# A change to a kernel

A Trainium2 kernel in Tile for eight cores. Each change is traced through the code before it is run; then its result is given, and at the end why.

## The inputs

From the reference program:

~~~python
kernel_name = 'mk_audio_tower_d1_tok_audfeat1024_r4_9bf7d6'
~~~

The reference program's inputs, by name, type and shape, before any split over the cores:

~~~text
x: bfloat16 [16, 256, 256]
L0_tok_W: bfloat16 [512, 256]
L0_tok_b: bfloat16 [256]
L0_attn_Wq: bfloat16 [1024, 256]
L0_attn_Wk: bfloat16 [1024, 256]
L0_attn_Wv: bfloat16 [1024, 256]
L0_attn_Wo: bfloat16 [256, 1024]
L0_attn_bo: bfloat16 [256]
L0_ffn_router_w: bfloat16 [256, 8]
L0_ffn_w1: bfloat16 [8, 256, 256]
L0_ffn_w2: bfloat16 [8, 256, 256]
L0_ffn_shared_gate_up: bfloat16 [256, 512]
L0_ffn_shared_down: bfloat16 [256, 256]
L0_ffn_shared_gate_w: bfloat16 [256, 1]
~~~

## The kernel

This version passes the check below.

~~~python
import contextlib
import concourse.bass as bass
from concourse import mybir
from concourse.libnrt import PhysicalAddress, get_dma_mask_from_physical, logical_to_physical_core_id
from concourse.masks import make_identity
F32 = mybir.dt.float32
BF16 = mybir.dt.bfloat16
U32 = mybir.dt.uint32
I32 = mybir.dt.int32
ACT = mybir.ActivationFunctionType
ALU = mybir.AluOpType
ET = mybir.EngineType
AX = mybir.AxisListType
P = 128
def input_shard_spec():
    return {"x": (("core_a", "core_b", "hbm"), None, None)}
def kernel(tc, ins, outs):
    nc = tc.nc
    out = outs[0]
    x = ins["x"]
    with contextlib.ExitStack() as st:
        cp = st.enter_context(tc.sbuf_pool(name="const", bufs=1))
        wk = st.enter_context(tc.sbuf_pool(name="work", bufs=3))
        dr = st.enter_context(tc.tile_pool(name="dr", bufs=1, space=bass.MemoryType.DRAM))
        pS = st.enter_context(tc.psum_pool(name="psS", bufs=2))
        pM = st.enter_context(tc.psum_pool(name="psM", bufs=4))
        xT = cp.tile([P, 2, 512], BF16, name="xT")
        tw = cp.tile([P, 4, 256], BF16, name="tw")
        tb = cp.tile([P, 256], BF16, name="tb")
        nc.sync.dma_start_transpose(out=xT[:, :, 0:256], in_=x[0])
        twr = ins["L0_tok_W"].rearrange("(k p) e -> p k e", p=P)
        nc.scalar.dma_start(out=tw[:, 2:4], in_=twr[:, 2:4])
        nc.scalar.dma_start(out=tb[:], in_=ins["L0_tok_b"][None, :].to_broadcast([P, 256]))
        nc.sync.dma_start(out=tw[:, 0:2], in_=twr[:, 0:2])
        nc.sync.dma_start_transpose(out=xT[:, :, 256:512], in_=x[1])
        wT = {w: cp.tile([P, 2, 1024], BF16, name=w + "T") for w in ("Wq", "Wk", "Wv")}
        woT = cp.tile([P, 8, 256], BF16, name="woT")
        for hf in range(2):
            for w in ("Wq", "Wk", "Wv"):
                nc.sync.dma_start_transpose(out=wT[w][:, :, 512 * hf:512 * hf + 512], in_=ins["L0_attn_" + w][512 * hf:512 * hf + 512, :])
        bo = cp.tile([P, 256], BF16, name="bo")
        nc.sync.dma_start(out=bo[:], in_=ins["L0_attn_bo"][None, :].to_broadcast([P, 256]))
        nc.sync.dma_start_transpose(out=woT[:], in_=ins["L0_attn_Wo"][:, :])
        rw = cp.tile([P, 2, 9], BF16, name="rw")
        nc.sync.dma_start(out=rw[:, :, 0:8], in_=ins["L0_ffn_router_w"].rearrange("(k p) e -> p k e", p=P))
        nc.sync.dma_start(out=rw[:, :, 8:9], in_=ins["L0_ffn_shared_gate_w"].rearrange("(k p) e -> p k e", p=P))
        w1 = cp.tile([P, 8, 2, 256], BF16, name="w1")
        w2 = cp.tile([P, 8, 2, 256], BF16, name="w2")
        for hf in range(2):
            sl = slice(4 * hf, 4 * hf + 4)
            nc.sync.dma_start(out=w1[:, sl], in_=ins["L0_ffn_w1"][sl].rearrange("e (k p) f -> p e k f", p=P))
            nc.sync.dma_start(out=w2[:, sl], in_=ins["L0_ffn_w2"][sl].rearrange("e (k p) f -> p e k f", p=P))
        sgu = cp.tile([P, 2, 512], BF16, name="sgu")
        nc.sync.dma_start(out=sgu[:], in_=ins["L0_ffn_shared_gate_up"].rearrange("(k p) f -> p k f", p=P))
        sd = cp.tile([P, 2, 256], BF16, name="sd")
        nc.sync.dma_start(out=sd[:], in_=ins["L0_ffn_shared_down"].rearrange("(k p) f -> p k f", p=P))
        warm = cp.tile([P, 512], BF16, name="warm")
        nc.vector.memset(warm[:], 0.0)
        ones = cp.tile([P, 1], BF16, name="ones")
        nc.vector.memset(ones[:], 1.0)
        tiny = cp.tile([P, 1], BF16, name="tiny")
        nhalf = cp.tile([P, 2], F32, name="nhalf")
        nc.vector.memset(nhalf[:], -0.5)
        keep = cp.tile([P, 1], F32, name="keep")
        nc.vector.memset(keep[:], 1.0)
        nc.vector.memset(keep[0:1, :], 0.0)
        ident = cp.tile([P, P], BF16, name="ident")
        make_identity(nc, ident[:])
        iota = cp.tile([P, 8], F32, name="iota")
        for e in range(8):
            nc.gpsimd.memset(iota[:, e:e + 1], float(e))
        V = cp.tile([P, 4, 16, 65], BF16, name="V")
        nc.gpsimd.memset(V[:, :, :, 64:65], 1.0)
        for t in (0, 2):
            nc.gpsimd.memset(V[0:1, t, :, 64:65], 0.0)
        combb = cp.tile([P, 2, 9, 2], BF16, name="combb")
        recv = cp.tile([P, 7, 4, 256], BF16, name="recv")
        def mm(o, l, r, s, e, **kw):
            return nc.tensor.matmul(o, l, r, start=s, stop=e, **kw)
        h = cp.tile([P, 4, 256], F32, name="h")
        hb = cp.tile([P, 4, 256], F32, name="hb")
        h2 = cp.tile([P, 4, 256], F32, name="h2")
        xnT = cp.tile([P, 2, 512], BF16, name="xnT")
        xn2T = cp.tile([P, 2, 512], BF16, name="xn2T")
        oS = cp.tile([P, 4, 1024], BF16, name="oS")
        oT = cp.tile([P, 8, 512], BF16, name="oT")
        den = cp.tile([P, 2, 8, 2, 2], F32, name="den")
        cb = cp.tile([P, 2, 9, 256], BF16, name="cb")
        mine = cp.tile([P, 4, 256], BF16, name="mine")
        def warmup(n):
            pw = pM.tile([P, 512], F32, name="pw", tag="m")
            for _ in range(n):
                mm(pw[:], warm[:, 0:P], warm[:], True, True)
        def token_proj(b, between=None):
            pr = pM.tile([P, 256], F32, name="pr", tag="m")
            for k in range(2):
                mm(pr[:], xT[:, k, b * 256:b * 256 + 1].to_broadcast([P, P]), tw[:, 2 + k, :], k == 0, k == 1)
            if between:
                between()
            rb = wk.tile([P, 256], BF16, name="rb", bufs=2)
            nc.vector.tensor_tensor(rb[:], pr[:], tb[:], op=ALU.add)
            pp = [pM.tile([P, 256], F32, name="pp", tag="m") for j in range(2)]
            for j in range(2):
                t = 2 * b + j
                for k in range(2):
                    mm(pp[j][:], xT[:, k, t * P:(t + 1) * P], tw[:, k, :], k == 0, False)
            for j in range(2):
                mm(pp[j][:], ident[:], rb[:], False, True)
                nc.scalar.activation(h[:, 2 * b + j, :], pp[j][:], ACT.Gelu)
        lnst = {}
        def bn(src, key, b, js=(0, 1)):
            if (key, b) not in lnst:
                lnst[key, b] = wk.tile([P, 2, 6], F32, name="stt")
            for j in js:
                nc.vector.bn_stats(lnst[key, b][:, j, :], src[:, 2 * b + j, :])
        def ln_stats(src, key, b):
            if (key, b) not in lnst:
                bn(src, key, b)
            stt = lnst[key, b]
            mv = wk.tile([P, 2, 2], F32, name="mv")
            ve = wk.tile([P, 2], F32, name="ve")
            rs = wk.tile([P, 2], F32, name="rs")
            for j in range(2):
                nc.vector.bn_aggr(mv[:, j, :], stt[:, j, :])
            nc.vector.tensor_scalar_add(ve[:], mv[:, :, 1], 1e-5)
            nc.gpsimd.tensor_tensor(rs[:], ve[:], nhalf[:], op=ALU.pow)
            lnst[key, b] = mv, rs
        def ln_norm(src, key, b):
            mv, rs = lnst[key, b]
            xn = wk.tile([P, 2, 256], BF16, name="xn")
            for j in range(2):
                nc.vector.tensor_scalar(xn[:, j, :], src[:, 2 * b + j, :], mv[:, j, 0:1], rs[:, j:j + 1], op0=ALU.subtract, op1=ALU.mult)
            lnst[key, b] = xn
        def ln_transpose(dstT, key, b, eng):
            xn = lnst.pop((key, b))
            pt = pM.tile([P, 2, 256], BF16, name="pt", tag="m")
            for j in range(2):
                for k in range(2):
                    nc.tensor.transpose(pt[:, k, j * P:(j + 1) * P], xn[:, j, k * P:(k + 1) * P], ident[:])
            copy(eng, dstT[:, :, b * 256:(b + 1) * 256], pt[:])
        def copy(eng, o, i):
            if eng == "v":
                nc.vector.tensor_copy(o, i)
            else:
                nc.scalar.copy(o, i)
        def v_proj(t, n):
            pv = pM.tile([P, 8, 64], F32, name="pv", tag="m")
            for k in range(2):
                mm(pv[:], xnT[:, k, t * P:(t + 1) * P], wT["Wv"][:, k, n * 512:(n + 1) * 512], k == 0, k == 1)
            dst = V[:, t, 8 * n:8 * n + 8, 0:64]
            if t % 2 == 0:
                nc.scalar.mul(dst, pv[:], keep[:, 0:1])
            else:
                nc.scalar.copy(dst, pv[:])
        qk = {}
        pqs = {}
        def qk_proj(u):
            b, p = divmod(u, 8)
            pq = pM.tile([P, 2, 256], F32, name="pq", tag="m")
            for i, w in enumerate(("Wq", "Wk")):
                for k in range(2):
                    mm(pq[:, i, :], wT[w][:, k, p * P:(p + 1) * P], xnT[:, k, b * 256:(b + 1) * 256], k == 0, k == 1)
            pqs[u] = pq
        def qk_copy(u):
            qk[u] = wk.tile([P, 2, 256], BF16, name="qk", bufs=5)
            pq = pqs.pop(u)
            if u == 0:
                nc.vector.tensor_copy(qk[u][:, 0], pq[:, 0])
                nc.scalar.copy(qk[u][:, 1], pq[:, 1])
            else:
                nc.vector.tensor_copy(qk[u][:], pq[:])
        pe = {}
        def scores(u):
            ps = pS.tile([P, 2, 2, 256], F32, name="ps", tag="s")
            t = qk.pop(u)
            for kt in range(2):
                for hh in range(2):
                    r = slice(64 * hh, 64 * hh + 64)
                    mm(ps[:, hh, kt, :], t[r, 1, kt * P:(kt + 1) * P], t[r, 0, :], True, True)
            pe[u] = wk.tile([P, 2, 2, 256], BF16, name="pe", bufs=3)
            nc.scalar.activation(pe[u][:], ps[:], ACT.Exp, scale=0.125)
        def safe_attention(b):
            toks = slice(b * 256, b * 256 + 256)
            Vf = V[:].rearrange("p t h d -> p t (h d)")
            with tc.For_i(0, 8, 1) as p:
                pq = pM.tile([P, 2, 256], F32, name="pq", tag="m")
                for i, w in enumerate(("Wq", "Wk")):
                    for k in range(2):
                        mm(pq[:, i, :], wT[w][:, k, bass.ds(p * P, P)], xnT[:, k, toks], k == 0, k == 1)
                t = wk.tile([P, 2, 256], BF16, name="qks", bufs=1)
                nc.vector.tensor_copy(t[:], pq[:])
                ps = pS.tile([P, 2, 2, 256], F32, name="ps", tag="s")
                for qt in range(2):
                    for hh in range(2):
                        r = slice(64 * hh, 64 * hh + 64)
                        mm(ps[:, hh, qt, :], t[r, 0, qt * P:(qt + 1) * P], t[r, 1, :], True, True)
                mx = wk.tile([P, 2, 2], F32, name="mx", bufs=1)
                nc.vector.reduce_max(mx[:], ps[:, :, :, 1:256], axis=AX.X)
                nc.vector.tensor_scalar_mul(mx[:], mx[:], -0.125)
                pr = wk.tile([P, 2, 2, 256], BF16, name="prs", bufs=1)
                for hh in range(2):
                    for qt in range(2):
                        nc.scalar.activation(pr[:, hh, qt, :], ps[:, hh, qt, :], ACT.Exp, bias=mx[:, hh, qt:qt + 1], scale=0.125)
                nc.vector.memset(pr[:, :, :, 0:1], 0.0)
                pt = pM.tile([P, 2, 2, 256], BF16, name="ptp", tag="m")
                for hh in range(2):
                    for qt in range(2):
                        for kt in range(2):
                            nc.tensor.transpose(pt[:, hh, kt, qt * P:(qt + 1) * P], pr[:, hh, qt, kt * P:(kt + 1) * P], ident[:])
                pp = wk.tile([P, 2, 2, 256], BF16, name="pps", bufs=1)
                nc.vector.tensor_copy(pp[:], pt[:])
                po = pM.tile([P, 2, 2, 65], F32, name="po", tag="m")
                for qt in range(2):
                    for hh in range(2):
                        for kt in range(2):
                            mm(po[:, qt, hh, :], pp[:, hh, kt, qt * P:(qt + 1) * P], Vf[:, 2 * b + kt, bass.ds(p * 130 + hh * 65, 65)], kt == 0, kt == 1)
                dn = wk.tile([P, 2, 2], F32, name="dns", bufs=1)
                nc.vector.tensor_scalar_add(dn[:], po[:, :, :, 64], 1e-10)
                nc.vector.reciprocal(dn[:], dn[:])
                ob = wk.tile([P, 2, 2, 64], BF16, name="obs", bufs=1)
                nc.vector.tensor_tensor(ob[:], po[:, :, :, 0:64], dn[:].unsqueeze(3).to_broadcast([P, 2, 2, 64]), op=ALU.mult)
                pto = pM.tile([P, 256], BF16, name="pto", tag="m")
                for j in range(2):
                    nc.tensor.transpose(pto[:, j * P:(j + 1) * P], ob[:, j].rearrange("p h d -> p (h d)"), ident[:])
                nc.vector.tensor_copy(oT[:, bass.ds(p, 1), toks].rearrange("p o t -> p (o t)"), pto[:])
        pos = {}
        def attend(u):
            b, p = divmod(u, 8)
            pp = pe.pop(u)
            po = pM.tile([P, 2, 2, 65], F32, name="po", tag="m")
            for qt in range(2):
                for hh in range(2):
                    for kt in range(2):
                        mm(po[:, qt, hh, :], pp[:, hh, kt, qt * P:(qt + 1) * P], V[:, 2 * b + kt, 2 * p + hh, :], kt == 0, kt == 1)
            pos[u] = po
        def attend_den(u):
            b, p = divmod(u, 8)
            nc.vector.tensor_scalar_add(den[:, b, p], pos[u][:, :, :, 64], 1e-10)
        rcs = {}
        def attend_rec(u):
            b, p = divmod(u, 8)
            rcs[u] = wk.tile([P, 2, 2], F32, name="rc")
            nc.vector.reciprocal(rcs[u][:], den[:, b, p])
        def attend_norm(u):
            b, p = divmod(u, 8)
            ov = oS[:, 2 * b:2 * b + 2, p * P:(p + 1) * P].rearrange("p t (h d) -> p t h d", h=2)
            nc.vector.tensor_tensor(ov, pos.pop(u)[:, :, :, 0:64], rcs.pop(u)[:].unsqueeze(3).to_broadcast([P, 2, 2, 64]), op=ALU.mult)
        def o_transpose(u, eng):
            b, p = divmod(u, 8)
            pto = pM.tile([P, 256], BF16, name="pto", tag="m")
            for j in range(2):
                nc.tensor.transpose(pto[:, j * P:(j + 1) * P], oS[:, 2 * b + j, p * P:(p + 1) * P], ident[:])
            copy(eng, oT[:, p, b * 256:(b + 1) * 256], pto[:])
        def wo_proj(b, j):
            py = pM.tile([P, 256], F32, name="py", tag="m")
            t = 2 * b + j
            for p in range(8):
                mm(py[:], oT[:, p, t * P:(t + 1) * P], woT[:, p, :], p == 0, p == 7)
            nc.vector.tensor_tensor(h2[:, t, :], py[:], hb[:, t, :], op=ALU.add)
        rt = {}
        def router_logits(b):
            pl = pM.tile([P, 2, 9], F32, name="pl", tag="m")
            for j in range(2):
                t = 2 * b + j
                for k in range(2):
                    mm(pl[:, j, :], xn2T[:, k, t * P:(t + 1) * P], rw[:, k, :], k == 0, k == 1)
            lg = wk.tile([P, 2, 9], F32, name="lg")
            nc.vector.tensor_copy(lg[:], pl[:])
            rt[b] = [lg]
        def router_top(b):
            lg = rt[b][0]
            top = wk.tile([P, 2, 8], F32, name="top")
            idx = wk.tile([P, 2, 8], U32, name="idx")
            for j in range(2):
                nc.vector.max(out=top[:, j, :], in_=lg[:, j, 0:8])
            for j in range(2):
                nc.vector.max_index(idx[:, j, :], top[:, j, :], lg[:, j, 0:8])
            nc.vector.tensor_tensor(lg[:, :, 0:8], lg[:, :, 0:8], top[:, :, 0:1].to_broadcast([P, 2, 8]), op=ALU.subtract)
            rt[b] = [lg, idx]
        def router_tanh(b):
            lg, idx = rt[b]
            th = wk.tile([P, 2, 9], F32, name="thr")
            nc.scalar.activation(th[:], lg[:], ACT.Tanh, scale=0.5)
            rt[b] = [th, idx]
        def router_mask(b):
            th, idx = rt[b]
            idf = wk.tile([P, 2, 2], F32, name="idf")
            m1 = wk.tile([P, 2, 8], F32, name="m1")
            m2 = wk.tile([P, 2, 8], F32, name="m2")
            rt[b] = [th, m1]
            ib = iota[:].unsqueeze(1).to_broadcast([P, 2, 8])
            nc.vector.tensor_copy(idf[:], idx[:, :, 0:2])
            yield
            nc.vector.tensor_tensor(m1[:], ib, idf[:, :, 0:1].to_broadcast([P, 2, 8]), op=ALU.is_equal)
            nc.vector.tensor_tensor(m2[:], ib, idf[:, :, 1:2].to_broadcast([P, 2, 8]), op=ALU.is_equal)
            yield
            nc.vector.tensor_tensor(m1[:], m1[:], m2[:], op=ALU.add)
        def router_rest(b):
            th, m1 = rt[b]
            ex = wk.tile([P, 2, 8], F32, name="ex")
            sm = wk.tile([P, 2], F32, name="sm")
            rsm = wk.tile([P, 2], F32, name="rsm")
            nc.vector.tensor_scalar(ex[:], th[:, :, 0:8], -1.0, 1.0, op0=ALU.mult, op1=ALU.add)
            yield
            nc.vector.reciprocal(ex[:], ex[:])
            yield
            nc.vector.scalar_tensor_tensor(ex[:], th[:, :, 0:8], 1.0, ex[:], op0=ALU.add, op1=ALU.mult)
            yield
            nc.vector.reduce_sum(sm[:], ex[:], axis=AX.X)
            yield
            nc.vector.tensor_tensor(m1[:], m1[:], ex[:], op=ALU.mult)
            yield
            nc.vector.reciprocal(rsm[:], sm[:])
            yield
            nc.vector.tensor_scalar(combb[:, b, 8, :].unsqueeze(2), th[:, :, 8:9], 0.5, 0.5, op0=ALU.mult, op1=ALU.add)
            yield
            nc.vector.tensor_tensor(combb[:, b, 0:8, :].rearrange("p e j -> p j e"), m1[:], rsm[:].unsqueeze(2).to_broadcast([P, 2, 8]), op=ALU.mult)
        def steps(g, n=99):
            for _ in range(n):
                if next(g, "end") == "end":
                    break
        def router_spread(b):
            cd = dr.tile([18, P], BF16, name="cd%d" % b, tag="cd%d" % b)
            with nc.allow_non_contiguous_dma(reason="2304 combine weights, transposed on their way to DRAM"):
                nc.sync.dma_start(out=cd[:].rearrange("x p -> p x"), in_=combb[:, b].rearrange("p e j -> p (e j)"))
            cf = cd[:].rearrange("(e j) p -> e (j p)", j=2)
            for lo, hi in ((0, 4), (4, 9)):
                nc.sync.dma_start(out=cb[:, b, lo:hi], in_=cf[lo:hi].unsqueeze(0).to_broadcast([P, hi - lo, 256]))
        acc = {}
        pgs = {}
        hss = {}
        def moe_hidden(b, j):
            toks = slice(b * 256, b * 256 + 256)
            ps = pS.tile([P, 2, 2, 256], F32, name="ps", tag="s")
            for i in range(2):
                for f in range(2):
                    for k in range(2):
                        lw = w1[:, 2 * j + i, k, f * P:(f + 1) * P] if j < 4 else sgu[:, k, i * 256 + f * P:i * 256 + (f + 1) * P]
                        mm(ps[:, i, f, :], lw, xn2T[:, k, toks], k == 0, k == 1)
            if (b, j) not in hss:
                hss[b, j] = wk.tile([P, 2, 2, 256], BF16, name="hs", bufs=10)
            hs = hss[b, j]
            n = 2 if j < 4 else 1
            nc.scalar.activation(hs[:, 0:n], ps[:, 0:n], ACT.Silu)
            if j == 4:
                pgs[b] = ps
        def moe_gate(b):
            hs = hss[b, 4]
            nc.vector.tensor_tensor(hs[:, 0], hs[:, 0], pgs.pop(b)[:, 1], op=ALU.mult)
        def moe_scale(b, j, half=None):
            hs = hss[b, j]
            for i in (half,) if half is not None else range(2 if j < 4 else 1):
                nc.vector.tensor_tensor(hs[:, i], hs[:, i], cb[:, b, 2 * j + i:2 * j + i + 1, :].to_broadcast([P, 2, 256]), op=ALU.mult)
        def moe_out(b, j, t, last):
            hs = hss[b, j]
            first = (b, t) not in acc
            if first:
                acc[b, t] = pM.tile([P, 256], F32, name="acc", tag="m")
            n = 2 if j < 4 else 1
            for i in range(n):
                for f in range(2):
                    r2 = w2[:, 2 * j + i, f, :] if j < 4 else sd[:, f, :]
                    mm(acc[b, t][:], hs[:, i, f, t * P:(t + 1) * P], r2, first and i == 0 and f == 0, last and i == n - 1 and f == 1)
        def finish(b, t):
            nc.vector.tensor_tensor(mine[:, 2 * b + t, :], acc[b, t][:], h2[:, 2 * b + t, :], op=ALU.add)
        st.enter_context(tc.manual_schedule(engines={ET.PE, ET.Activation, ET.DVE, ET.Pool, ET.SP}))
        warmup(6)
        token_proj(0)
        bn(h, "a", 0)
        ln_stats(h, "a", 0)
        token_proj(1)
        nc.scalar.activation(tiny[:], ones[:], ACT.Exp)
        warmup(4)
        ln_norm(h, "a", 0)
        ln_transpose(xnT, "a", 0, "v")
        qk_proj(0)
        qk_copy(0)
        v_proj(0, 0)
        bn(h, "a", 1)
        qk_proj(1)
        qk_copy(1)
        ln_stats(h, "a", 1)
        scores(0)
        v_proj(1, 0)
        qk_proj(2)
        qk_copy(2)
        for t in range(4):
            nc.gpsimd.tensor_tensor(hb[:, t, :], h[:, t, :], bo[:], op=ALU.add)
        for s in range(7):
            nc.gpsimd.memset(recv[:, s], 0.0)
        cc = st.enter_context(tc.collective(replica_groups=[list(range(8))], shared_outs=[recv[:]], sems=3))
        late = {0: [lambda: ln_norm(h, "a", 1)], 1: [lambda: v_proj(0, 1)], 2: [lambda: ln_transpose(xnT, "a", 1, "v")], 3: [lambda: v_proj(1, 1)], 5: [lambda: v_proj(2, 0)], 6: [lambda: v_proj(3, 0)],
                9: [lambda: wo_proj(0, 0), lambda: bn(h2, "b", 0, (0,)), lambda: wo_proj(0, 1), lambda: bn(h2, "b", 0, (1,)), lambda: ln_stats(h2, "b", 0)],
                10: [lambda: v_proj(2, 1), lambda: ln_norm(h2, "b", 0)],
                11: [lambda: v_proj(3, 1), lambda: ln_transpose(xn2T, "b", 0, "a")],
                12: [lambda: router_logits(0), lambda: router_top(0)]}
        g1 = wk.tile([P, 64], F32, name="g1", bufs=1)
        g2 = wk.tile([P, 64], F32, name="g2", bufs=1)
        cnt = wk.tile([P, 1], F32, name="cnt", bufs=1)
        cntb = wk.tile([P, 1], BF16, name="cntb", bufs=1)
        flag = wk.tile([1, 1], I32, name="flag", bufs=1)
        dall = den[:].rearrange("p a b c d -> p (a b c d)")
        rest = None
        def project(u):
            if u < 16:
                qk_proj(u)
                qk_copy(u)
        for u in range(16):
            if u < 2:
                scores(u + 1)
            elif u % 2 == 0:
                if u < 14:
                    scores(u + 1)
                    scores(u + 2)
            else:
                project(u + 3)
            attend(u)
            if u == 13:
                router_tanh(0)
                rest = router_mask(0)
            if u == 14:
                steps(rest)
                rest = router_rest(0)
            attend_den(u)
            if rest:
                steps(rest, 1)
            attend_rec(u)
            if u == 15:
                nc.vector.tensor_scalar(g1[:], dall, 1e-2, None, op0=ALU.is_ge)
            if rest:
                steps(rest, 1)
            attend_norm(u)
            if u < 2 or u % 2 == 0:
                project(u + 3)
            if u == 13:
                scores(15)
            for f in late.get(u, ()):
                f()
            if u == 14:
                moe_hidden(0, 0)
                steps(rest, 2)
            if 0 < u < 15:
                o_transpose(u - 1, "v" if u < 9 else "a")
        def send(i, ts):
            for arm in tc.SwitchCoreId([ET.Pool], n=512):
                r = arm.logical % 8
                if r == 0:
                    if i == 0:
                        cc.wait_entry_barrier(synchronizes=[recv[:]])
                    total = 0
                    for s in range(1, 8):
                        sp = logical_to_physical_core_id(arm.logical + s, arm.node_id_4)
                        total += bin(get_dma_mask_from_physical(sp, arm.pa.phys)).count("1")
                    cc.wait_inc(cc.sems[i], total, acquire=[recv[:, :, ts, :]])
                else:
                    dp = logical_to_physical_core_id(arm.logical - r, arm.node_id_4)
                    pa = PhysicalAddress.from_phys(dp, node_id=arm.node_id_4)
                    cc.remote_dma(recv[:, r - 1, ts, :], mine[:, ts, :], remote_sem=cc.sems[i], pid=pa.pnc, routing_id=pa.rid, dma_engine_mask=get_dma_mask_from_physical(arm.pa.phys, dp))
        ot = out.rearrange("(r b) n d -> n r b d", b=2)
        def store(b, j):
            for lo, hi in (((127, 255),) if j else ((15, 127), (0, 15))):
                s = slice(0, 128) if j else slice(lo + 1, hi + 1)
                nc.sync.dma_start(out=ot[lo:hi, 0, b, :], in_=mine[s, 2 * b + j, :])
            for lo, hi in (((127, 255),) if j else ((15, 127), (0, 15))):
                s = slice(0, 128) if j else slice(lo + 1, hi + 1)
                nc.sync.dma_start(out=ot[lo:hi, 1:8, b, :], in_=recv[s, :, 2 * b + j, :])
        nc.vector.scalar_tensor_tensor(g2[:], dall, 1e30, g1[:], op0=ALU.is_le, op1=ALU.mult)
        steps(rest, 1)
        nc.vector.reduce_sum(cnt[:], g2[:], axis=AX.X)
        steps(rest, 1)
        nc.vector.tensor_copy(cntb[:], cnt[:])
        steps(rest)
        router_spread(0)
        moe_hidden(0, 1)
        o_transpose(14, "v")
        pf = pM.tile([1, 1], F32, name="pf", tag="m")
        mm(pf[:], cntb[:], ones[:], True, True)
        nc.vector.tensor_copy(flag[:], pf[:])
        o_transpose(15, "v")
        moe_hidden(0, 2)
        good = nc.values_load(flag[0:1, 0:1], min_val=0, max_val=8192)
        with tc.If(good < 8192):
            for b in range(2):
                safe_attention(b)
            for j in range(2):
                wo_proj(0, j)
            ln_stats(h2, "b", 0)
            ln_norm(h2, "b", 0)
            ln_transpose(xn2T, "b", 0, "a")
            router_logits(0)
            router_top(0)
            router_tanh(0)
            steps(router_mask(0))
            steps(router_rest(0))
            router_spread(0)
            for j in range(3):
                moe_hidden(0, j)
        wo_proj(1, 0)
        bn(h2, "b", 1, (0,))
        wo_proj(1, 1)
        bn(h2, "b", 1, (1,))
        ln_stats(h2, "b", 1)
        moe_hidden(0, 3)
        moe_hidden(0, 4)
        moe_scale(0, 0)
        ln_norm(h2, "b", 1)
        moe_scale(0, 1)
        moe_out(0, 0, 0, False)
        moe_out(0, 0, 1, False)
        ln_transpose(xn2T, "b", 1, "v")
        moe_scale(0, 2, 0)
        moe_out(0, 1, 0, False)
        router_logits(1)
        moe_scale(0, 2, 1)
        router_top(1)
        router_tanh(1)
        rest = router_mask(1)
        steps(rest, 2)
        moe_gate(0)
        steps(rest)
        rest = router_rest(1)
        moe_out(0, 1, 1, False)
        steps(rest)
        router_spread(1)
        moe_out(0, 2, 0, False)
        moe_out(0, 2, 1, False)
        moe_hidden(1, 4)
        moe_scale(0, 3)
        moe_hidden(1, 0)
        moe_out(0, 3, 0, False)
        moe_out(0, 3, 1, False)
        moe_scale(0, 4)
        moe_gate(1)
        for t in range(2):
            moe_out(0, 4, t, True)
            finish(0, t)
        send(0, slice(0, 2))
        store(0, 1)
        store(0, 0)
        moe_hidden(1, 1)
        moe_hidden(1, 2)
        moe_hidden(1, 3)
        for j in range(5):
            moe_scale(1, j)
        for t in range(2):
            for j in range(5):
                moe_out(1, j, t, j == 4)
            finish(1, t)
            send(1 + t, slice(2 + t, 3 + t))
            store(1, t)
~~~

## The check

Each version is built for the chip and then run in the instruction-level simulator with its race detector on. The run must end, and the outputs must be finite and agree with the reference within bounds. A version can fail by a data race, a semaphore race, a deadlock, NaN or inf, wrong values, a read of memory that it has not written, or a refusal by the build. The simulator fills memory that was never written with NaN and refuses most reads of bytes that still belong to an earlier tile. Tile gives a tile its slot at its first write; tiles of one tag take their slots in the order in which the code first writes them, while other ready work may be reordered; a deadlock over slots is found when the kernel is built.

## Change 1, to the kernel above

~~~diff
--- before.py
+++ after.py
@@ -108,31 +108,29 @@
                 mm(pp[j][:], ident[:], rb[:], False, True)
                 nc.scalar.activation(h[:, 2 * b + j, :], pp[j][:], ACT.Gelu)
         lnst = {}
+        xns = {}
+        def ln_tiles(key, b):
+            if (key, b) not in lnst:
+                lnst[key, b] = [cp.tile([P, 2, n], F32, name="ln%s%d%d" % (key, b, i)) for i, n in enumerate((6, 2, 1, 1))]
+            return lnst[key, b]
         def bn(src, key, b, js=(0, 1)):
-            if (key, b) not in lnst:
-                lnst[key, b] = wk.tile([P, 2, 6], F32, name="stt")
+            stt = ln_tiles(key, b)[0]
             for j in js:
-                nc.vector.bn_stats(lnst[key, b][:, j, :], src[:, 2 * b + j, :])
-        def ln_stats(src, key, b):
-            if (key, b) not in lnst:
-                bn(src, key, b)
-            stt = lnst[key, b]
-            mv = wk.tile([P, 2, 2], F32, name="mv")
-            ve = wk.tile([P, 2], F32, name="ve")
-            rs = wk.tile([P, 2], F32, name="rs")
+                nc.vector.bn_stats(stt[:, j, :], src[:, 2 * b + j, :])
+        def ln_stats(key, b):
+            stt, mv, ve, rs = ln_tiles(key, b)
             for j in range(2):
                 nc.vector.bn_aggr(mv[:, j, :], stt[:, j, :])
-            nc.vector.tensor_scalar_add(ve[:], mv[:, :, 1], 1e-5)
-            nc.gpsimd.tensor_tensor(rs[:], ve[:], nhalf[:], op=ALU.pow)
-            lnst[key, b] = mv, rs
+            nc.vector.tensor_scalar_add(ve[:, :, 0], mv[:, :, 1], 1e-5)
+            nc.gpsimd.tensor_tensor(rs[:, :, 0], ve[:, :, 0], nhalf[:], op=ALU.pow)
         def ln_norm(src, key, b):
-            mv, rs = lnst[key, b]
+            _, mv, _, rs = ln_tiles(key, b)
             xn = wk.tile([P, 2, 256], BF16, name="xn")
             for j in range(2):
-                nc.vector.tensor_scalar(xn[:, j, :], src[:, 2 * b + j, :], mv[:, j, 0:1], rs[:, j:j + 1], op0=ALU.subtract, op1=ALU.mult)
-            lnst[key, b] = xn
+                nc.vector.tensor_scalar(xn[:, j, :], src[:, 2 * b + j, :], mv[:, j, 0:1], rs[:, j, :], op0=ALU.subtract, op1=ALU.mult)
+            xns[key, b] = xn
         def ln_transpose(dstT, key, b, eng):
-            xn = lnst.pop((key, b))
+            xn = xns.pop((key, b))
             pt = pM.tile([P, 2, 256], BF16, name="pt", tag="m")
             for j in range(2):
                 for k in range(2):
@@ -251,12 +249,19 @@
             for j in range(2):
                 nc.tensor.transpose(pto[:, j * P:(j + 1) * P], oS[:, 2 * b + j, p * P:(p + 1) * P], ident[:])
             copy(eng, oT[:, p, b * 256:(b + 1) * 256], pto[:])
-        def wo_proj(b, j):
-            py = pM.tile([P, 256], F32, name="py", tag="m")
+        pys = {}
+        def wo_mm(b, j):
+            if (b, j) not in pys:
+                pys[b, j] = pM.tile([P, 256], F32, name="py", tag="m")
             t = 2 * b + j
             for p in range(8):
-                mm(py[:], oT[:, p, t * P:(t + 1) * P], woT[:, p, :], p == 0, p == 7)
-            nc.vector.tensor_tensor(h2[:, t, :], py[:], hb[:, t, :], op=ALU.add)
+                mm(pys[b, j][:], oT[:, p, t * P:(t + 1) * P], woT[:, p, :], p == 0, p == 7)
+        def wo_add(b, j):
+            t = 2 * b + j
+            nc.vector.tensor_tensor(h2[:, t, :], pys.pop((b, j))[:], hb[:, t, :], op=ALU.add)
+        def wo_proj(b, j):
+            wo_mm(b, j)
+            wo_add(b, j)
         rt = {}
         def router_logits(b):
             pl = pM.tile([P, 2, 9], F32, name="pl", tag="m")
@@ -367,7 +372,7 @@
         warmup(6)
         token_proj(0)
         bn(h, "a", 0)
-        ln_stats(h, "a", 0)
+        ln_stats("a", 0)
         token_proj(1)
         nc.scalar.activation(tiny[:], ones[:], ACT.Exp)
         warmup(4)
@@ -379,7 +384,7 @@
         bn(h, "a", 1)
         qk_proj(1)
         qk_copy(1)
-        ln_stats(h, "a", 1)
+        ln_stats("a", 1)
         scores(0)
         v_proj(1, 0)
         qk_proj(2)
@@ -390,7 +395,7 @@
             nc.gpsimd.memset(recv[:, s], 0.0)
         cc = st.enter_context(tc.collective(replica_groups=[list(range(8))], shared_outs=[recv[:]], sems=3))
         late = {0: [lambda: ln_norm(h, "a", 1)], 1: [lambda: v_proj(0, 1)], 2: [lambda: ln_transpose(xnT, "a", 1, "v")], 3: [lambda: v_proj(1, 1)], 5: [lambda: v_proj(2, 0)], 6: [lambda: v_proj(3, 0)],
-                9: [lambda: wo_proj(0, 0), lambda: bn(h2, "b", 0, (0,)), lambda: wo_proj(0, 1), lambda: bn(h2, "b", 0, (1,)), lambda: ln_stats(h2, "b", 0)],
+                9: [lambda: wo_proj(0, 0), lambda: bn(h2, "b", 0, (0,)), lambda: wo_proj(0, 1), lambda: bn(h2, "b", 0, (1,)), lambda: ln_stats("b", 0)],
                 10: [lambda: v_proj(2, 1), lambda: ln_norm(h2, "b", 0)],
                 11: [lambda: v_proj(3, 1), lambda: ln_transpose(xn2T, "b", 0, "a")],
                 12: [lambda: router_logits(0), lambda: router_top(0)]}
@@ -473,18 +478,22 @@
         router_spread(0)
         moe_hidden(0, 1)
         o_transpose(14, "v")
+        o_transpose(15, "v")
+        wo_mm(1, 0)
         pf = pM.tile([1, 1], F32, name="pf", tag="m")
         mm(pf[:], cntb[:], ones[:], True, True)
         nc.vector.tensor_copy(flag[:], pf[:])
-        o_transpose(15, "v")
+        wo_add(1, 0)
+        bn(h2, "b", 1, (0,))
         moe_hidden(0, 2)
         good = nc.values_load(flag[0:1, 0:1], min_val=0, max_val=8192)
         with tc.If(good < 8192):
             for b in range(2):
                 safe_attention(b)
-            for j in range(2):
-                wo_proj(0, j)
-            ln_stats(h2, "b", 0)
+            for b, j in ((0, 0), (0, 1), (1, 0)):
+                wo_proj(b, j)
+                bn(h2, "b", b, (j,))
+            ln_stats("b", 0)
             ln_norm(h2, "b", 0)
             ln_transpose(xn2T, "b", 0, "a")
             router_logits(0)
@@ -495,11 +504,9 @@
             router_spread(0)
             for j in range(3):
                 moe_hidden(0, j)
-        wo_proj(1, 0)
-        bn(h2, "b", 1, (0,))
         wo_proj(1, 1)
         bn(h2, "b", 1, (1,))
-        ln_stats(h2, "b", 1)
+        ln_stats("b", 1)
         moe_hidden(0, 3)
         moe_hidden(0, 4)
         moe_scale(0, 0)
@@ -542,8 +549,11 @@
         moe_hidden(1, 3)
         for j in range(5):
             moe_scale(1, j)
+        for j in range(2):
+            for t in range(2):
+                moe_out(1, j, t, False)
         for t in range(2):
-            for j in range(5):
+            for j in range(2, 5):
                 moe_out(1, j, t, j == 4)
             finish(1, t)
             send(1 + t, slice(2 + t, 3 + t))
~~~

### Trace

1. The hunks in order.
 - LayerNorm helpers: `stt/mv/ve/rs` leave the rotating `wk` pool for four `cp` tiles per (key, b), shapes [P,2,6], [P,2,2], [P,2,1], [P,2,1]. `xn` moves to the dict `xns`, and `ln_stats` loses its `src` argument and its implicit `bn`.
 - `wo_proj` is split into `wo_mm` (PE, PSUM tag "m") and `wo_add` (DVE), joined by the dict `pys`.
 - Call sites of `ln_stats` are renamed: "a" 0, "a" 1, and the list `late[9]`.
 - Before the `If`: `o_transpose(15)` and `wo_mm(1, 0)` go ahead of `pf`; `wo_add(1, 0)` and `bn(h2, "b", 1, (0,))` follow the flag copy.
 - Inside the `If`: three `wo_proj`+`bn` pairs, then `ln_stats("b", 0)`.
 - After the `If`: `wo_proj(1, 0)` and its `bn` are gone.
 - Tail: `moe_out(1, 0..1, t)` for both t comes first, then j = 2..4 per t.

2. Do the `cp` statistics tiles collide, given bufs=1? Names are `"ln%s%d%d" % (key, b, i)`: lna00..lna03, lna10.., lnb00.., lnb10.., sixteen distinct names. The existing `wT` comprehension already gets separate tiles by `name=` in this pool. The space is 48+16+8+8 bytes for each of four keys, a few hundred bytes with padding, while three-slot `wk` tiles disappear, so no sum is needed.

3. Are the new operands legal? `ve[:, :, 0]` of a [P,2,1] tile is [P,2], matching `mv[:, :, 1]` and `nhalf[:]` [P,2]. The `pow` on Pool reads and writes SBUF only. `rs[:, j, :]` is [P,1] F32, and `mv[:, j, 0:1]` is [P,1] F32, so the two pointer scalars share a dtype, which the Trainium skill's Vector engine page requires. All start at partition 0.

4. Is each statistic written before its read? For "a" 0: `bn(h, "a", 0)` writes both j, `ln_stats("a", 0)` aggregates, `ln_norm` follows. For "a" 1: `bn` comes after `v_proj(0, 0)`, `ln_stats` after `qk_copy(1)`, `ln_norm` at u=0. For "b" 0: u=9 writes j=0 and then j=1 before `ln_stats`. For "b" 1: j=0 is written before the `If`, j=1 after it, then `ln_stats("b", 1)`. Dropping the implicit `bn` therefore leaves no unwritten half; the two explicit calls in every case supply it.

5. Does a second use of `xns` or the tiles break? `ln_transpose` pops ("b", 0) at u=11; the `If` body's `ln_norm` sets it again with a fresh `xn`, and that body's transpose pops it. ("b", 1) is set only after the `If`. The `lnb0*` tiles are rewritten in the `If` by DVE and Pool; their earlier reader, `ln_norm` at u=10, is tracked by Tile through the same tile objects.

6. The moved region on PE: transposes of u=14 (two), transposes of u=15 (two), eight matmuls of `wo_mm(1, 0)`, the `pf` matmul, then `moe_hidden(0, 2)`. On DVE: copy to oT p=6, copy to oT p=7, flag copy, `wo_add`, `bn_stats`. `wo_mm(1, 0)` has t=2 and reads `oT[:, p, 256:384]` for p=0..7. Units 8..13 were transposed during u=9..14, 14 and 15 just now. So p=7 is written before it is read: `o_transpose(15, "v")` stands directly above. Its own source `oS[:, 2:4, 896:1024]` comes from `attend_norm(15)`, traced earlier.

7. Can these two queues wait on each other? PE needs the DVE copy of p=7 for `wo_mm`; that copy needs only PE transposes before it. DVE's flag copy needs the `pf` matmul, which needs `cntb` from an earlier DVE copy. `wo_add` needs the eight matmuls, already before `pf` on PE. Every edge points backward in the written order, so no cycle forms.

8. Slots of tag "m": four banks. `ps` takes 2×2×256×4 = 4096 bytes, two banks, and two bufs give four; pM has the other four. New tenants are pto14, pto15, py, pf: exactly four. Older tenants po14, po15, pto13 have their final reads written earlier (`attend_norm`, copy at u=14). Two ptos free at their copies; py and pf both end by `wo_add`. The `If` body then starts with no pM tile pending. Separate slots mean separate banks, so DVE reading pf and PE writing elsewhere do not share one.

9. Does `pys` survive wrongly into the `If`? `wo_add(1, 0)` pops (1, 0), so `wo_proj(1, 0)` inside allocates a fresh py. On the safe branch `safe_attention` rewrites oT for b=0 and b=1, then the loop rewrites h2 rows 0, 1, 2 and the matching statistics. Row 3 comes after the `If`. Thus h2[:,2] and stt[:,0] of "b" 1, produced early from the fast attention, are both replaced when the flag is low; `for b, j in ((0, 0), (0, 1), (1, 0))` includes the third pair. Nothing else consumed the early row: `ln_stats("b", 1)` is later.

10. On the normal branch, what was removed after the `If`? `wo_proj(1, 0)` and its `bn`; both now run above, with `hb[:, 2]` written by Pool long before. The flag condition and `values_load` operands are unchanged.

11. Tail by hand. j=0, t=0: (1,0) is not in `acc`, so the tile is made and `start` is true at i=0, f=0. j=0, t=1: acc (1,1), the same. j=1 for both: `first` false, start false, stop false. Then t=0 with j=2,3 (last False), j=4 n=1: stop at f=1; `finish(1, 0)`. Then t=1 the same. Ten hs contributions per token block in total: 4×2×2+2 = 18 matmuls each, as before, and none repeated.

12. Could the two open groups clear each other's bits? The Trainium skill's PSUM page says the first matmul clears its whole bank on the quadrants written, which would ruin a group sharing that bank. Each `acc` is its own pM tile, padded to a bank, so (1,0) and (1,1) lie in different banks. DVE reading acc (1,0) while PE writes acc (1,1) is likewise on separate banks.

13. Slots there: py(1,1), acc00, acc01, pt, pl, acc10, acc11. acc00 and acc01 are read by `finish(0, t)` before `moe_hidden(1, 1)`; at most two old ones were live with pt and pl. acc10 and acc11 fit, with all earlier readers upstream. acc11 now spans `send(1, ...)`, a branch on Pool only; hs tiles and h2 span it too, and Pool never touches PSUM. The hs tag has ten slots for ten (b, j), with the `If` reusing `hss` entries.

14. Sends and stores: `finish(1, t)` still precedes `send(1 + t, ...)` and `store(1, t)`, with sems 1 and 2 and the same slices. No increment or wait count changes.

15. Weighing: no fault was found. The riskiest new access is the early h2 row 2 and its `bn` slice, which could go stale on the safe branch; the (1, 0) pair in the `If` loop closes that. The next is the two open accumulators, closed by separate pM tiles. The forecast is a pass.

Verdict before the run: it passes the check (chance of passing: 90 in 100).

### Result

The version passed the check.

## Why change 1 passed

A near version deadlocked:

~~~text
concourse.bass_interp.DeadlockException: Deadlock detected!
Tile pq_981 (needed by I-969, BassTileLoopBlock from kernel.py::183) is waiting for a slot of tag 'm' of pool 'psM' (bufs=4); only 1 of that tag's slots is held (by py_945), but this control-flow block can't start until as many are free as its body uses.
If the tiles on a line above must be live at the same time, raise bufs= for their tag or give some of them another tag.
Core 0 deadlocked waiting for tile slot pq_981 (space=PSUM, bytes=262144, tag=Some("m_psM_106")) in instruction I-969
[cut]
~~~

From that version to this one:

~~~diff
--- before.py
+++ after.py
@@ -487,10 +487,8 @@
         bn(h2, "b", 1, (0,))
         moe_hidden(0, 2)
-        wo_mm(1, 1)
         good = nc.values_load(flag[0:1, 0:1], min_val=0, max_val=8192)
         with tc.If(good < 8192):
             for b in range(2):
                 safe_attention(b)
-            wo_mm(1, 1)
             for b, j in ((0, 0), (0, 1), (1, 0)):
                 wo_proj(b, j)
@@ -507,5 +505,5 @@
             for j in range(3):
                 moe_hidden(0, j)
-        wo_add(1, 1)
+        wo_proj(1, 1)
         bn(h2, "b", 1, (1,))
         ln_stats("b", 1)
~~~

The place most likely to break is the boundary of `with tc.If(good < 8192)`. The output projection of token block 1 now starts before it, and any PSUM tile of tag "m" still held there takes a slot from the body.

The deciding rule is in the message: a control-flow block "can't start until as many are free as its body uses". The loop in `safe_attention` writes `pq`, `ptp`, `po` and `pto`, all tag "m", and `psM` has `bufs=4`, so the loop needs all four slots.

The near version called `wo_mm(1, 1)` before the `If` and released that tile only in `wo_add(1, 1)` after it. The message reports "only 1 of that tag's slots is held (by py_945)". Three free slots are too few for I-969, and the release comes after the block that is waiting. That is a cycle, found at build, so no program reached a chip.

Here only `wo_mm(1, 0)` runs early, and `wo_add(1, 0)` pops its tile before the `If`. `pf` ends with the copy to `flag`. `wo_proj(1, 1)` takes and reads its tile after the `If`, so none of the four slots is held when the loop starts.

What the early `wo_add(1, 0)` and its `bn` carry across the `If` holds no "m" slot: row 2 of `h2`, and the "b" 1 statistics, which are now `cp` tiles. The third pair, `(1, 0)`, rewrites both on the safe branch.

The trace in hindsight. Step 8 decided it, with "The `If` body then starts with no pM tile pending". It did not count the four tiles the loop in `safe_attention` needs, and step 15 ranked stale `h2` data above the slots.

Step 4 is false in "the two explicit calls in every case": "a" 0 and "a" 1 each have one `bn` call, which writes both halves.

Step 11 is false in "Ten hs contributions per token block": the loops give nine `hs` slices, 4×2+1 (eight routed experts and the shared one), and with two f each that is the 18 matmuls it states.

The pass settles the doubts about slots and queue cycles. Whether the check's inputs take the safe branch is not shown. No step rested on a left-out line.

To carry over. When work is moved ahead of a Tile `If` or loop, count the slots of each tag that the body uses, since the message's rule asks for that many free (the loop's `pq` has had its last read before `ptp` is written, yet all four slots are wanted), and, where the body needs all of a tag's slots, check that every tile of that tag written before the block and not used in its body has its last read before the block too. A single slot held across it by a tile that the body does not use deadlocks the build when the body needs them all.
